# A change to a kernel

A Trainium2 kernel in Tile for eight cores. Each change is traced through the code before it is run; then its result is given, and at the end why.

## The inputs

From the reference program:

~~~python
kernel_name = 'mk_perceiver_d1_seqx_r4_0cb857'
~~~

The reference program's inputs, by name, type and shape, before any split over the cores:

~~~text
x: bfloat16 [128, 32, 256]
ctx_1024: bfloat16 [128, 257, 256]
L0_xattn_Wq: bfloat16 [256, 256]
L0_xattn_Wkv: bfloat16 [256, 512]
L0_attn_Wq: bfloat16 [256, 256]
L0_attn_Wk: bfloat16 [256, 256]
L0_attn_Wv: bfloat16 [256, 256]
L0_ffn_W1: bfloat16 [256, 64]
L0_ffn_b1: bfloat16 [64]
L0_ffn_W2: bfloat16 [64, 8]
L0_ffn_b2: bfloat16 [8]
L0_ffn_Wa: bfloat16 [8, 256, 1024]
L0_ffn_Wb: bfloat16 [8, 1024, 256]
~~~

## The kernel

This version passes the check below. Parts that the changes do not touch are left out, as marked.

~~~python
import math
import concourse.bass as bass
from concourse import mybir
from concourse.kernels.custom_comms.operand import DstId, remote_transfer
from concourse.libnrt import PhysicalAddress, get_dma_mask_from_physical, logical_to_physical_core_id
F32 = mybir.dt.float32
BF = mybir.dt.bfloat16
ACT = mybir.ActivationFunctionType
ALU = mybir.AluOpType
AX = mybir.AxisListType
NB, T, D, KL = 16, 32, 256, 257
NE, DFF = 8, 1024
NSL = 3 * NB
EARLY = 4
SPLIT = 5
GAMMA = 0.96875
ALL = ("core_a", "core_b", "hbm")
def input_shard_spec():
    return {"x": (ALL, None, None), "ctx_1024": (ALL, None, None)}
def kernel(tc, ins, outs):
    nc = tc.nc
    out = outs[0]
    with (
        tc.sbuf_pool(name="const", bufs=1) as cp,
        tc.sbuf_pool(name="main", bufs=1) as mp,
    ):
        ep_cm = tc.sbuf_pool(name="early", bufs=1)
        ep = ep_cm.__enter__()
        def wtile(shape, name):
            return cp.tile(shape, BF, name=name)
        kxd = lambda a: a[:, :].rearrange("(c p) e -> p c e", p=128)
        x_sb = ep.tile([128, 4, D], BF, name="x_sb")
        x_src = ins["x"][:, :, :].rearrange("(tt b) t d -> (b t) tt d", b=4)
        ctxn = ep.tile([128, NB, 2, D], BF, name="ctxn")
        ctxl = ep.tile([4, 4, D], BF, name="ctxl")
# ... lines 36 to 39 left out
        x_tm = ep.tile([128, 4, D], BF, name="x_tm")
        nc.sync.dma_start(out=x_sb[:, 0:2], in_=x_src[:, 0:2])
        nc.scalar.dma_start(out=x_sb[:, 2:4], in_=x_src[:, 2:4])
        nc.sync.dma_start(out=wq_x[:], in_=kxd(ins["L0_xattn_Wq"]))
        nc.scalar.dma_start(out=wkv_x[:, :, 0:D], in_=kxd(ins["L0_xattn_Wkv"])[:, :, 0:D])
        nc.sync.dma_start(out=ctxl[:], in_=ctx[:, 256:257, :].rearrange("(g j) k d -> j g (k d)", j=4))
        for g in range(4):
            for h in range(2):
                bs = slice(4 * g + 2 * h, 4 * g + 2 * h + 2)
                nc.sync.dma_start(out=ctxn[:, bs].rearrange("p b c d -> p b (c d)"), in_=ctx[bs, 0:256, :].rearrange("b (p c) d -> p b (c d)", c=2))
        nc.sync.dma_start(out=wkv_x[:, :, D:2 * D], in_=kxd(ins["L0_xattn_Wkv"])[:, :, D:2 * D])
        nc.sync.dma_start(out=wv_a[:], in_=kxd(ins["L0_attn_Wv"]))
        nc.sync.dma_start(out=x_tm[:], in_=ins["x"][:, :, :].rearrange("b (a q) d -> (b a) q d", a=8))
        nc.sync.dma_start(out=wq_a[:], in_=kxd(ins["L0_attn_Wq"]))
        nc.sync.dma_start(out=wk_a[:], in_=kxd(ins["L0_attn_Wk"]))
        nc.sync.dma_start(out=w1[:], in_=kxd(ins["L0_ffn_W1"]))
        nc.sync.dma_start(out=w2[:], in_=ins["L0_ffn_W2"][:, :])
        nc.sync.dma_start(out=b1[:], in_=ins["L0_ffn_b1"][:].rearrange("(h o) -> h o", o=1))
        nc.sync.dma_start(out=b2[:], in_=ins["L0_ffn_b2"][:].rearrange("(o e) -> o e", o=1))
        wa, wb = [], []
        for e in range(NE):
            wa.append(wtile([128, 2, DFF], f"wa{e}"))
            wb.append(wtile([128, 8, D], f"wb{e}"))
        def load_expert(e):
            return [nc.sync.dma_start(out=wa[e][:], in_=ins["L0_ffn_Wa"][e].rearrange("(c p) f -> p c f", p=128)),
                    nc.sync.dma_start(out=wb[e][:], in_=ins["L0_ffn_Wb"][e].rearrange("(c p) d -> p c d", p=128))]
        for e in range(EARLY):
            load_expert(e)
        PE, SA, DV, PL = (getattr(mybir.EngineType, n) for n in ("PE", "Activation", "DVE", "Pool"))
        man_cm = tc.manual_schedule(engines={PE, SA, DV, PL})
        man_cm.__enter__()
        nc.scalar.preload_act_table_set("exp_and_others")
        zeros = cp.tile([128, 512], BF, name="zeros")
        nc.vector.memset(zeros[:], 0.0)
        identf = cp.tile([128, 128], F32, name="identf")
        nc.gpsimd.memset(identf[:], 0.0)
        nc.gpsimd.affine_select(out=identf[:], in_=identf[:], compare_op=ALU.not_equal, fill=1.0, base=0,
                                pattern=[[-1, 128]], channel_multiplier=1)
        nhalf = cp.tile([128, 4], F32, name="nhalf")
        nc.gpsimd.memset(nhalf[:], -0.5)
        plk = ep.tile([128, 4, 128], BF, name="plk")
        nc.gpsimd.memset(plk[:], 0.0)
        ident = cp.tile([128, 128], BF, name="ident")
        nc.vector.tensor_copy(out=ident[:], in_=identf[:])
        delta = cp.tile([128, T], F32, name="delta")
        nc.vector.tensor_reduce(out=delta[:], in_=identf[:].rearrange("p (j t) -> p t j", t=T), axis=AX.X, op=ALU.add)
        bsel = cp.tile([128, NB], BF, name="bsel")
        t8sel = cp.tile([128, 8], F32, name="t8sel")
        bmask = cp.tile([128, 4], BF, name="bmask")
        with nc.allow_low_precision(reason="0/1 values"):
            nc.vector.tensor_reduce(out=bmask[:], in_=identf[:].rearrange("p (j t) -> p j t", t=T), axis=AX.X, op=ALU.add)
            nc.vector.tensor_reduce(out=bsel[:], in_=identf[:].rearrange("p (b a) -> p b a", b=NB), axis=AX.X, op=ALU.add)
        nc.vector.tensor_reduce(out=t8sel[:], in_=identf[:].rearrange("p (b a) -> p a b", b=NB), axis=AX.X, op=ALU.add)
        def normalise(eng, dst, src, sc_):
            eng.tensor_scalar(out=dst, in0=src, scalar1=sc_[0], scalar2=sc_[1], op0=ALU.subtract, op1=ALU.mult)
        aT = mp.tile([128, 2, 512], BF, name="aT")
        aTt = ep.tile([128, 2, 512], BF, name="aTt")
        xn2 = ep.tile([128, 4, D], BF, name="xn2")
        xn2T = ep.tile([128, 2, 512], BF, name="xn2T")
        dv = mp.tile([128, 4, T], BF, name="dv")
        lp_cm = tc.sbuf_pool(name="ln", bufs=4)
        lp = lp_cm.__enter__()
        psz_cm, psm_cm = tc.psum_pool(name="psZ", bufs=2), tc.psum_pool(name="psM", bufs=2)
        psz, psm = psz_cm.__enter__(), psm_cm.__enter__()
        psx_cm = tc.psum_pool(name="psX", bufs=1)
        psx = psx_cm.__enter__()
        px = [psx.tile([128, 2, D], F32, name=f"px{h}") for h in range(2)]
        ap_cm, psa_cm = tc.sbuf_pool(name="attn", bufs=3), tc.psum_pool(name="psA", bufs=2)
        ap, psa = ap_cm.__enter__(), psa_cm.__enter__()
        def pmm(shape, dt, name):
            return psm.tile(shape, dt, name=name, tag="mm")
        def ppc(shape, dt, name):
            return psa.tile(shape, dt, name=name, tag="pc")
        def dummy(n):
            for i in range(n):
                nc.tensor.matmul(px[i % 2][:].rearrange("p q d -> p (q d)"), lhsT=zeros[:, 0:128], rhs=zeros[:], start=True, stop=True)
        dummy(6)
        st1, mv1, rs1, rp1, rn1 = (lp.tile([128, 4, k], F32, name=f"ln1{i}") for i, k in enumerate((6, 2, 1, 1, 1)))
        nm1 = lp.tile([128, 2], F32, name="nm1")
        xn = ep.tile([128, 4, D], BF, name="xn")
# ... lines 120 to 123 left out
        for g in range(2, 4):
            nc.vector.bn_stats(out=st1[:, g, :], in_=x_sb[:, g, :])
            if g == 2:
                nc.vector.tensor_scalar(out=nm1[:].unsqueeze(2), in0=mv1[:, 0:2, 0:1], scalar1=-1.0, scalar2=None, op0=ALU.mult)
        for g in range(2, 4):
            nc.vector.bn_aggr(out=mv1[:, g, :], in_=st1[:, g, :])
        nc.vector.tensor_scalar(out=rs1[:], in0=mv1[:, :, 1:2], scalar1=1e-5, scalar2=None, op0=ALU.add)
        nc.gpsimd.tensor_tensor(out=rs1[:], in0=rs1[:], in1=nhalf[:].unsqueeze(2), op=ALU.pow)
        nc.gpsimd.tensor_scalar(out=rp1[:], in0=rs1[:], scalar1=1.0 / 16, scalar2=None, op0=ALU.mult)
        nc.gpsimd.tensor_scalar(out=rn1[:], in0=rs1[:], scalar1=-1.0 / 16, scalar2=None, op0=ALU.mult)
        for g in range(2):
            nc.scalar.activation(out=xn[:, g, :], in_=x_sb[:, g, :], func=ACT.Identity, bias=nm1[:, g:g + 1], scale=1.0)
        for g in range(2, 4):
            nc.vector.tensor_scalar(out=xn[:, g, :], in0=x_sb[:, g, :], scalar1=mv1[:, g, 0:1], scalar2=None, op0=ALU.subtract)
        wT = []
        for w, name in ((wq_x, "wqT"), (wkv_x, "wkT")):
            wt = ep.tile([128, 2, D], BF, name=name)
            pt = ppc([128, 2, 2, 128], BF, "pt")
            for ec in range(2):
                for c in range(2):
                    nc.tensor.transpose(pt[:, ec, c, :], w[:, c, 128 * ec:128 * ec + 128], ident[:])
            (nc.scalar.copy if name == "wqT" else nc.vector.tensor_copy)(out=wt[:], in_=pt[:].rearrange("p e c q -> p e (c q)"))
            wT.append(wt)
        dummy(2)
        wqk = ep.tile([128, 2, D], BF, name="wqk")
        pw2 = pmm([128, 2, D], F32, "pw")
        for c in range(2):
            for ec in range(2):
                nc.tensor.matmul(pw2[:, c, :], lhsT=wT[0][:, ec, 128 * c:128 * c + 128], rhs=wT[1][:, ec, :], start=ec == 0, stop=ec == 1)
        nc.scalar.copy(out=wqk[:], in_=pw2[:])
        xnT = ep.tile([128, 2, 512], BF, name="xnT")
        pt = ppc([128, 2, 512], BF, "ptx")
# ... lines 156 to 159 left out
        selrep = cp.tile([128, 16, 128], BF, name="selrep")
        for j in range(4):
            nc.gpsimd.tensor_copy(out=selrep[:, 4 * j:4 * j + 4].rearrange("p q (b a) -> p q b a", a=8),
                                  in_=identf[:, 32 * j:32 * j + 32].rearrange("p (a q) -> p q a", q=4).unsqueeze(2).to_broadcast([128, 4, NB, 8]))
        x2 = mp.tile([128, 4, D], F32, name="x2")
        base = mp.tile([128, 4, D], F32, name="base")
        xn3b = mp.tile([128, 4, D], BF, name="xn3b")
        nreg = mp.tile([1, 4 * NE], mybir.dt.int32, name="nreg")
        s2 = mp.tile([128, 4, 128], BF, name="s2")
        b1f = mp.tile([64, 1], F32, name="b1f")
        p8 = mp.tile([128, NE, 8, NB], BF, name="p8")
        cslot = mp.tile([128, NE], F32, name="cslot")
        lg = mp.tile([128, NE], F32, name="lg")
        msk = mp.tile([128, NE], BF, name="msk")
        mask8 = cp.tile([128, 8, NSL], BF, name="mask8")
        ones16 = cp.tile([128, 128], BF, name="ones16")
        low16 = cp.tile([128, 128], BF, name="low16")
        def constants0():
            nc.gpsimd.tensor_copy(out=mask8[:], in_=t8sel[:].unsqueeze(2).to_broadcast([128, 8, NSL]))
            nc.gpsimd.tensor_copy(out=ones16[:], in_=t8sel[:, 0:1].to_broadcast([128, 128]))
            nc.gpsimd.affine_select(out=low16[:].rearrange("p (b a) -> p b a", a=8), in_=ones16[:].rearrange("p (b a) -> p b a", a=8),
                                    compare_op=ALU.is_gt, fill=0.0, base=0, pattern=[[8, NB], [0, 8]], channel_multiplier=-1)
        iota1 = cp.tile([128, NSL, NE], F32, name="iota1")
        slotpat = cp.tile([128, 8, NB], BF, name="slotpat")
        iota16 = cp.tile([128, 8, NB], F32, name="iota16")
        def constants1():
            nc.gpsimd.iota(iota1[:], pattern=[[1, NSL], [0, NE]], base=1, channel_multiplier=0, allow_small_or_imprecise_dtypes=True)
            nc.gpsimd.iota(iota16[:], pattern=[[0, 8], [1, NB]], base=2, channel_multiplier=0, allow_small_or_imprecise_dtypes=True)
            nc.gpsimd.tensor_tensor(out=iota16[:], in0=iota16[:], in1=mask8[:, :, 0:NB], op=ALU.mult)
            nc.gpsimd.tensor_scalar(out=slotpat[:], in0=iota16[:], scalar1=-1.0, scalar2=None, op0=ALU.add)
        creg = cp.tile([1, 8], mybir.dt.int32, name="creg")
        ntie = cp.tile([128, NE, NE], F32, name="ntie")
        gam = cp.tile([128, T], F32, name="gam")
        ones = cp.tile([128, 128], F32, name="ones")
        one8 = cp.tile([128, NE], F32, name="one8")
        e8 = cp.tile([128, NE], F32, name="e8")
        zT = mp.tile([128, 2, T, 64], BF, name="zT")
        w1f = mp.tile([128, 2, 64], F32, name="w1f")
        w2f = mp.tile([65, NE], F32, name="w2f")
        hr = mp.tile([65, NB, 8], F32, name="hr")
        wp2 = mp.tile([128, 8, 64], F32, name="wp2")
        cm = mp.tile([128, NE], BF, name="cm")
# ... lines 202 to 215 left out
        why = "counts of selected batches: at most 16 each and 48 in all"
        def load(ap, engine, lo, hi):
            _, v = nc.values_load_multi_w_load_instructions(ap, engines=[engine], min_val=lo, max_val=hi,
                                                            skip_runtime_bounds_check_because=why)
            return v
        onesb = cp.tile([128, 128], BF, name="onesb")
        nc.gpsimd.memset(onesb[:], 1.0)
        wvT = ep.tile([128, 2, D], BF, name="wvT")
        wvb0 = ep.tile([128, D], F32, name="wvb0")
        wvb = mp.tile([128, D], F32, name="wvb")
        wvt = mp.tile([128, 1], F32, name="wvt")
# ... lines 227 to 241 left out
        ctxT = ep.tile([128, NB, 2, KL + 1], BF, name="ctxT")
        def last_keys():
            pl_ = pmm([128, 2, NB], BF, "plast")
            for g in range(4):
                for c in range(2):
                    nc.tensor.transpose(pl_[:, c, 4 * g:4 * g + 4], ctxl[:, g, 128 * c:128 * c + 128], ident[0:4, 0:4])
            nc.vector.tensor_copy(out=ctxT[:, :, :, 256], in_=pl_[:].rearrange("p c b -> p b c"))
        def ctx_T(g, jj, engine, pool=ppc):
            pc = pool([128, 2, 2, 256], BF, "pc")
            b0 = 4 * g + 2 * jj
            for j in range(2):
                for c in range(2):
                    for kc in range(2):
                        nc.tensor.transpose(pc[:, j, c, 128 * kc:128 * kc + 128], ctxn[:, b0 + j, kc, 128 * c:128 * c + 128], ident[:])
            (nc.vector.tensor_copy if engine == DV else nc.scalar.copy)(out=ctxT[:, b0:b0 + 2, :, 0:256], in_=pc[:])
        def scores(g):
            sc = scs[g] = psz.tile([128, KL], F32, name="sc", tag="z")
            for c in range(2):
                for j in range(4):
                    nc.tensor.matmul(sc[32 * j:32 * j + 32, :], lhsT=qkT[:, c, 128 * g + 32 * j:128 * g + 32 * j + 32],
                                     rhs=ctxT[:, 4 * g + j, c, 0:KL], start=c == 0, stop=c == 1, tile_position=(0, 32 * j))
        def softmax_a(g):
            nmx = ap.tile([128, 1], F32, name="nmx")
            nc.vector.reduce_max(out=nmx[:], in_=scs[g][:], axis=AX.X)
            nc.vector.tensor_tensor(out=nmx[:], in0=nmx[:], in1=rn1[:, g, :], op=ALU.mult)
            pr = prs[g] = ap.tile([128, KL], BF, name="pr")
            sm = sums[g] = ap.tile([128, 1], F32, name="sm")
            nc.scalar.activation(out=pr[:], in_=scs[g][:], func=ACT.Exp, bias=nmx[:], scale=rp1[:, g, :], accum_out=sm[:])
        def softmax_b(g):
            nc.vector.reciprocal(out=sums[g][:], in_=sums[g][:])
            nc.vector.tensor_scalar(out=prs[g][:], in0=prs[g][:], scalar1=sums[g][:], scalar2=None, op0=ALU.mult)
            nc.vector.tensor_tensor(out=plk[:, g, 0:4], in0=bmask[:], in1=prs[g][:, 256:257].to_broadcast([128, 4]), op=ALU.mult)
        def probs_T(g):
            pp = pmm([128, 3, 128], BF, "pp")
            for kc in range(2):
                nc.tensor.transpose(pp[:, kc, :], prs[g][:, 128 * kc:128 * kc + 128], ident[:])
            nc.tensor.transpose(pp[:, 2, :], plk[:, g, :], ident[:])
            prT = prTs[g] = ap.tile([128, 3, 128], BF, name="prT")
            nc.vector.tensor_copy(out=prT[:], in_=pp[:])
        def attend(g):
            pa = pmm([128, 2, 128], F32, "pa")
            for c in range(2):
                for j in range(4):
                    for kc in range(2):
                        nc.tensor.matmul(pa[:, c, 32 * j:32 * j + 32], lhsT=ctxn[:, 4 * g + j, kc, 128 * c:128 * c + 128],
                                         rhs=prTs[g][:, kc, 32 * j:32 * j + 32], start=c + j + kc == 0, stop=False)
            for c in range(2):
                nc.tensor.matmul(pa[:, c, :], lhsT=ctxl[:, g, 128 * c:128 * c + 128], rhs=prTs[g][0:4, 2, :], start=False, stop=c == 1)
            gs = slice(128 * g, 128 * g + 128)
            nc.scalar.copy(out=aT[:, :, gs], in_=pa[:])
        def reorder(g):
            gs = slice(128 * g, 128 * g + 128)
            nc.gpsimd.tensor_copy(out=aTt[:].rearrange("p c (q x) -> p c q x", q=4)[:, :, :, 32 * g:32 * g + 32],
                                  in_=aT[:, :, gs].rearrange("p c (x q) -> p c q x", q=4))
        ln2 = {}
        def residual(g):
            po = ln2[g] = ppc([128, D], F32, "po") if g < 2 else psz.tile([128, D], F32, name="po", tag="z")
            nc.tensor.matmul(po[:], lhsT=ident[:], rhs=x_sb[:, g, :], start=True, stop=False)
        def project(g):
            po = ln2[g]
            for c in range(2):
                nc.tensor.matmul(po[:], lhsT=aT[:, c, 128 * g:128 * g + 128], rhs=wkv_x[:, c, D:2 * D], start=False, stop=c == 1)
            st, mv, rs, nm, u = (lp.tile([128, k], F32, name=f"ln2{i}") for i, k in enumerate((6, 2, 1, 1, 1)))
            nc.vector.bn_stats(out=st[:], in_=po[:])
            nc.vector.bn_aggr(out=mv[:], in_=st[:])
            nc.vector.tensor_scalar(out=rs[:], in0=mv[:, 1:2], scalar1=1e-5, scalar2=None, op0=ALU.add)
            nc.gpsimd.tensor_tensor(out=rs[:], in0=rs[:], in1=nhalf[:, 0:1], op=ALU.pow)
            ln2[g] = (po, mv[:, 0:1], rs[:], nm[:], u[:])
        def rowsum(g):
            junk = ap.tile([128, D], F32, name="junk")
            nc.vector.tensor_tensor_reduce(out=junk[:], in0=ln2[g][0][:], in1=wvb[:], scale=1.0, scalar=0.0,
                                           op0=ALU.mult, op1=ALU.add, accum_out=ln2[g][4])
        def norm2(g):
            po, mean, rs, nm, u = ln2[g]
            if g < 3:
                nc.gpsimd.tensor_scalar(out=nm, in0=mean, scalar1=rs, scalar2=-1.0, op0=ALU.mult, op1=ALU.mult)
            nc.gpsimd.tensor_scalar(out=dv[:, g, :], in0=delta[:], scalar1=u, scalar2=rs, op0=ALU.mult, op1=ALU.mult)
            if g < 3:
                nc.scalar.activation(out=xn2[:, g, :], in_=po[:], func=ACT.Identity, bias=nm, scale=rs)
            else:
                normalise(nc.vector, xn2[:, g, :], po[:], (mean, rs))
        def xn2_T(g, engine):
            pt = pmm([128, 2, 128], BF, "ptr")
            for c in range(2):
                nc.tensor.transpose(pt[:, c, :], xn2[:, g, 128 * c:128 * c + 128], ident[:])
            dst = xn2T[:].rearrange("p c (q x) -> p c q x", q=4)[:, :, :, 32 * g:32 * g + 32]
            (nc.vector.tensor_copy if engine == DV else nc.scalar.copy)(out=dst, in_=pt[:].rearrange("p c (x q) -> p c q x", q=4))
# ... lines 329 to 331 left out
        qkT = ep.tile([128, 2, 512], BF, name="qkT")
# ... lines 333 to 398 left out
        gmine = mp.tile([128, 2 * T], F32, name="gmine")
        nc.vector.tensor_copy(out=gmine[:], in_=pg[:].rearrange("p c t -> p (c t)"))
        gall = ep.tile([128, 8, 2 * T], F32, name="gall")
        with tc.collective(replica_groups=[list(range(8))], shared_outs=[gall[:]], sems=1) as cc:
            (recv,) = cc.sems
            inc = cc.remote_dma_broadcast_einops(gall[:], gmine[:], remote_sem=recv, repeat="R p f -> S p R f")
            cc.wait_inc(recv, inc, acquire=[gall[:]])
        for e in range(EARLY, NE):
            for dma in load_expert(e):
                tc.add_manual_dep(dma.ins, cc.last_trigger.ins.name,
# ... lines 409 to 411 left out
        for g in range(1, 3):
            xn2_T(g, SA)
        psa_cm.__exit__(None, None, None)
        psb_cm = tc.psum_pool(name="psB", bufs=1)
        ps1 = psb_cm.__enter__()
        constants2()
        nc.gpsimd.tensor_scalar(out=w1f[:], in0=w1[:], scalar1=1.0 / T, scalar2=None, op0=ALU.mult)
        nc.gpsimd.tensor_copy(out=w2f[0:64, :], in_=w2[:])
        nc.gpsimd.tensor_copy(out=w2f[64:65, :], in_=b2[:])
        nc.gpsimd.tensor_copy(out=b1f[:], in_=b1[:])
        xn2_T(3, DV)
        pq2 = [psz.tile([128, 2, D], F32, name="pq2", tag="z") for h in range(2)]
        q2 = ep.tile([128, 4, D], F32, name="q2")
        for q in range(4):
            for c in range(2):
                nc.tensor.matmul(pq2[q // 2][:, q % 2, :], lhsT=xn2T[:, c, 128 * q:128 * q + 128], rhs=wq_a[:, c, :], start=c == 0, stop=c == 1)
            if q % 2:
                nc.scalar.copy(out=q2[:, q - 1:q + 1, :], in_=pq2[q // 2][:])
        for q in range(4):
            for c in range(2):
                nc.tensor.matmul(px[q // 2][:, q % 2, :], lhsT=aTt[:, c, 128 * q:128 * q + 128], rhs=wkv_x[:, c, D:2 * D], start=False, stop=False)
        nc.scalar.preload_act_table_set("gelu_apprx_tanh_and_others")
        if True:
          if True:
            gsum = mp.tile([128, 2, T], BF, name="gsum")
            with nc.allow_low_precision(reason="bf16 matmul operand"):
                nc.vector.tensor_reduce(out=gsum[:].rearrange("p c t -> p (c t)"), in_=gall[:].rearrange("p r f -> p f r"), axis=AX.X, op=ALU.add)
            pm = ps1.tile([128, 2, T], F32, name="pm", tag="pg")
# ... lines 440 to 442 left out
            sTb = mp.tile([128, 2, T], BF, name="sTb")
            with nc.allow_low_precision(reason="bf16 matmul operand"):
                for dc in range(2):
                    nc.vector.tensor_tensor_scan(out=sTb[:, dc, 1:T], data0=gam[:, 1:T], data1=pm[:, dc, 1:T], initial=0.0, op0=ALU.mult, op1=ALU.add)
            nc.vector.tensor_copy(out=sTb[:, :, 0:1], in_=sTb[:, :, 1:2])
            def warm(n):
                for i in range(n):
                    nc.tensor.matmul(pz[i % 2][:], lhsT=zeros[:, 0:128], rhs=zeros[:], start=True, stop=True)
            one_pe, nb_pe, eight_pe, t_pe = load(creg[0:1, 0:4], PE, 1, 512)
            one_sa, nb_sa, _, t_sa, w_sa_, two_sa = load(creg[0:1, 0:6], SA, 1, 512)
            one_dv, nb_dv, _, t_dv = load(creg[0:1, 0:4], DV, 1, 512)
            pS = [pmm([128, 2, T, 8], F32, "pS") for h in range(2)]
            for q in range(4):
                for jj in range(4):
                    nc.tensor.matmul(pS[q // 2][:, q % 2, :, :].rearrange("p t (dc j) -> p j dc t", dc=2)[:, jj], lhsT=selrep[:, 4 * jj + q, :],
                                     rhs=sTb[:], start=True, stop=True)
            st3, mv3, rs3, nm3 = (lp.tile([128, 4, k], F32, name=f"ln3{i}", bufs=1) for i, k in enumerate((6, 2, 1, 1)))
            def product(q):
                pxq = px[q // 2][:, q % 2, :]
                prod = lp.tile([128, D], BF, name="prod")
                nc.vector.tensor_tensor(out=prod[:], in0=q2[:, q, :], in1=pS[q // 2][:, q % 2, :, :].rearrange("p t j -> p (t j)"), op=ALU.mult)
                nc.tensor.matmul(pxq, lhsT=ident[:], rhs=prod[:], start=False, stop=q % 2 == 1)
            def stats(q):
                nc.vector.bn_stats(out=st3[:, q, :], in_=px[q // 2][:, q % 2, :])
            def scale(h):
                qs = slice(2 * h, 2 * h + 2)
                for q in range(2 * h, 2 * h + 2):
                    nc.vector.bn_aggr(out=mv3[:, q, :], in_=st3[:, q, :])
                nc.vector.tensor_scalar(out=rs3[:, qs], in0=mv3[:, qs, 1:2], scalar1=1e-5, scalar2=None, op0=ALU.add)
                nc.gpsimd.tensor_tensor(out=rs3[:, qs], in0=rs3[:, qs], in1=nhalf[:, 0:2].unsqueeze(2), op=ALU.pow)
                nc.vector.tensor_scalar(out=nm3[:, qs], in0=mv3[:, qs, 0:1], scalar1=-1.0, scalar2=None, op0=ALU.mult)
                nc.gpsimd.tensor_tensor(out=nm3[:, qs], in0=nm3[:, qs], in1=rs3[:, qs], op=ALU.mult)
            def norm3(q):
                pxq = px[q // 2][:, q % 2, :]
                if q == 2:
                    normalise(nc.vector, xn3b[:, q, :], pxq, (mv3[:, q, 0:1], rs3[:, q, :]))
                else:
                    nc.scalar.activation(out=xn3b[:, q, :], in_=pxq, func=ACT.Identity, bias=nm3[:, q, :], scale=rs3[:, q, :])
            product(0)
# ... lines 482 to 494 left out
            pz = [psz.tile([128, 512], F32, name=f"pz{c}", tag="z") for c in range(2)]
            pp_ = ps1.tile([128, 2, NB], F32, name="ppool", tag="pg")
# ... lines 497 to 499 left out
            pooled = mp.tile([128, 2, NB], F32, name="pooled")
            nc.vector.tensor_copy(out=pooled[:], in_=pp_[:])
            ph = ps1.tile([64, NB], F32, name="ph", tag="small")
            for c in range(2):
                nc.tensor.matmul(ph[:], lhsT=w1f[:, c, :], rhs=pooled[:, c, :], start=c == 0, stop=c == 1)
            warm(2)
            nc.scalar.activation(out=hr[0:64, :, :], in_=ph[:].unsqueeze(2).to_broadcast([64, NB, 8]), func=ACT.Tanh, bias=b1f[:], scale=1.0)
            for q in range(4):
                nc.scalar.copy(out=x2[:, q, :], in_=px[q // 2][:, q % 2, :])
            for q in range(4):
                nc.gpsimd.tensor_tensor(out=base[:, q, :], in0=xn3b[:, q, :], in1=x2[:, q, :], op=ALU.add)
            pl = ps1.tile([128, NE], F32, name="pl", tag="small")
            nc.tensor.matmul(pl[:], lhsT=hr[:].rearrange("h b a -> h (b a)"), rhs=w2f[:], start=True, stop=True)
            warm(4)
            nc.vector.tensor_copy(out=lg[:], in_=pl[:])
            df = mp.tile([128, NE, NE], F32, name="df")
            nc.vector.tensor_tensor(out=df[:], in0=lg[:].unsqueeze(1).to_broadcast([128, NE, NE]),
                                    in1=lg[:].unsqueeze(2).to_broadcast([128, NE, NE]), op=ALU.subtract)
            nc.vector.tensor_tensor(out=df[:], in0=df[:], in1=ntie[:], op=ALU.is_gt)
            rank = mp.tile([128, NE], F32, name="rank")
            nc.vector.tensor_reduce(out=rank[:], in_=df[:], axis=AX.X, op=ALU.add)
            nc.vector.tensor_scalar(out=msk[:], in0=rank[:], scalar1=2.5, scalar2=None, op0=ALU.is_lt)
            pslot = ps1.tile([128, 4, NE], F32, name="pslot", tag="small")
            nc.tensor.matmul(pslot[:, 1, :], lhsT=ones16[:], rhs=msk[:], start=True, stop=True)
            nc.tensor.matmul(pslot[:, 0, :], lhsT=low16[:], rhs=msk[:], start=True, stop=True)
            nc.vector.tensor_tensor_scan(out=cm[:, 1:NE], data0=one8[:, 1:NE], data1=msk[:, 0:NE - 1], initial=0.0, op0=ALU.mult, op1=ALU.add)
            nreg_v = nreg[:].rearrange("o (e k) -> o e k", k=4)
            nc.vector.tensor_scalar(out=nreg_v[:, :, 1], in0=pslot[0:1, 1, :], scalar1=1.0, scalar2=None, op0=ALU.max)
            nc.vector.tensor_scalar(out=nreg_v[:, :, 0], in0=nreg_v[:, :, 1], scalar1=float(T), scalar2=None, op0=ALU.mult)
            nc.vector.scalar_tensor_tensor(out=cslot[:], in0=pslot[:, 0, :], scalar=1.0, in1=msk[:], op0=ALU.add, op1=ALU.mult)
            def gather_matrix(e):
                nc.vector.tensor_scalar(out=p8[:, e], in0=slotpat[:], scalar1=cslot[:, e:e + 1], scalar2=None, op0=ALU.is_equal)
            gather_matrix(0)
            gather_matrix(1)
            warm(2)
            nc.tensor.matmul(pslot[:, 2, :], lhsT=ones16[:], rhs=cm[:], start=True, stop=True)
            nc.tensor.matmul(pslot[:, 3, :], lhsT=low16[:], rhs=msk[:], start=True, stop=False)
            nc.tensor.matmul(pslot[:, 3, :], lhsT=ones16[:], rhs=cm[:], start=False, stop=True)
            nc.vector.tensor_copy(out=nreg_v[:, :, 2], in_=pslot[0:1, 2, :])
            slotm = mp.tile([128, NE], F32, name="slotm")
            nc.vector.scalar_tensor_tensor(out=slotm[:], in0=pslot[:, 3, :], scalar=1.0, in1=msk[:, :], op0=ALU.add, op1=ALU.mult)
            warm(2)
          nlm = mp.tile([128, 1], F32, name="nlm")
          pe = mp.tile([128, NE], F32, name="pe")
          eqs = mp.tile([128, NSL, NE], F32, name="eqs")
          wsel = mp.tile([128, NE], F32, name="wsel")
          wsum = mp.tile([128, 1], F32, name="wsum")
          weq = mp.tile([128, NSL, NE], F32, name="weq")
          wp1 = mp.tile([128, NSL], F32, name="wp1")
          def weights(step):
            if step == 0:
                nc.vector.tensor_reduce(out=nlm[:], in_=lg[:, :], axis=AX.X, op=ALU.max)
                nc.gpsimd.tensor_scalar(out=pe[:], in0=lg[:, :], scalar1=nlm[:], scalar2=None, op0=ALU.subtract)
                nc.gpsimd.tensor_tensor(out=pe[:], in0=e8[:, :], in1=pe[:], op=ALU.pow)
                nc.vector.tensor_tensor(out=eqs[:], in0=iota1[:], in1=slotm[:].unsqueeze(1).to_broadcast([128, NSL, NE]), op=ALU.is_equal)
            elif step == 1:
                nc.vector.tensor_tensor(out=wsel[:], in0=pe[:], in1=msk[:, :], op=ALU.mult)
                nc.vector.reduce_sum(out=wsum[:], in_=wsel[:], axis=AX.X)
                nc.vector.reciprocal(out=wsum[:], in_=wsum[:])
                nc.vector.tensor_scalar(out=wsel[:], in0=wsel[:], scalar1=wsum[:], scalar2=None, op0=ALU.mult)
                nc.gpsimd.tensor_tensor(out=weq[:], in0=eqs[:], in1=wsel[:].unsqueeze(1).to_broadcast([128, NSL, NE]), op=ALU.mult)
            elif step == 2:
                nc.vector.tensor_reduce(out=wp1[:], in_=weq[:], axis=AX.X, op=ALU.add)
                nc.gpsimd.tensor_tensor(out=wp2[:, :, 0:NSL], in0=mask8[:], in1=wp1[:].unsqueeze(1).to_broadcast([128, 8, NSL]), op=ALU.mult)
          psb_cm.__exit__(None, None, None)
          psx_cm.__exit__(None, None, None)
          ap_cm.__exit__(None, None, None)
          lp_cm.__exit__(None, None, None)
          ep_cm.__exit__(None, None, None)
          wp_cm = tc.sbuf_pool(name="work", bufs=2, reuse_waits="tile")
          wp = wp_cm.__enter__()
          mine = wp.tile([128, 4, D], BF, name="mine", bufs=1)
          every = wp.tile([128, 2, 8, 2, D], BF, name="every", bufs=1)
          nc.gpsimd.memset(every[:], 0.0)
          with tc.psum_pool(name="psC", bufs=2) as ps:
            xgs, hTs, regs, r_t = {}, {}, {}, {}
            def load_counts(e):
                w_pe, n_pe = load(nreg[0:1, 4 * e:4 * e + 2], PE, 1, NB * T)
                w_sa, n_sa = load(nreg[0:1, 4 * e:4 * e + 2], SA, 1, NB * T)
                n_dv, o_dv = load(nreg[0:1, 4 * e + 1:4 * e + 3], DV, 0, NSL)
                r_g, r_w = nc.tensor.shape_register(2 * e), nc.tensor.shape_register(2 * e + 1)
                one, pad = (one_pe, one_pe), [(one_pe, one_pe)] * 2
                nc.tensor.move_shape([r_g, r_w], [[(one_pe, n_pe), (nb_pe, eight_pe), *pad], [(one_pe, w_pe), one, *pad]])
                a_g, a_x, a_h = (nc.scalar.shape_register(3 * e + i) for i in range(3))
                pad = [(one_sa, one_sa)] * 2
                nc.scalar.move_shape([a_g, a_x, a_h], [[(nb_sa, t_sa), (one_sa, n_sa), *pad], [(one_sa, t_sa), (t_sa, n_sa), *pad],
                                                       [(one_sa, w_sa), (w_sa_, two_sa), *pad]])
                d_g, d_x = (nc.vector.shape_register(2 * e + i) for i in range(2))
                pad = [(one_dv, one_dv)] * 2
                nc.vector.move_shape([d_g, d_x], [[(nb_dv, t_dv), (one_dv, n_dv), *pad], [(one_dv, t_dv), (t_dv, n_dv), *pad]])
                regs[e] = (r_g, r_w, a_g, a_x, a_h, d_g, d_x, o_dv)
                if e >= SPLIT:
                    r_t[e] = nc.tensor.shape_register(16 + e)
                    nc.tensor.move_shape([r_t[e]], [[(one_pe, nb_pe), (t_pe, n_pe), (one_pe, one_pe), (one_pe, one_pe)]])
            def gather(e):
                r_g, _, a_g, a_x, _, d_g, d_x, _ = regs[e]
                xg = xgs[e] = wp.tile([128, 2, NB, T], BF, name="xg")
                for c in range(2):
                    pgt = pmm([128, 4, 8, NB], F32, "pgt")
                    for q in range(4):
                        nc.tensor.matmul(pgt[:, q].shape_from_register(r_g), lhsT=xn3b[:, q, 128 * c:128 * c + 128],
                                         rhs=p8[:, e].shape_from_register(r_g), start=True, stop=True)
                    src = pgt[:].rearrange("p q a s -> p s (q a)")
                    if c == 0:
                        nc.vector.tensor_copy(out=xg[:, c].shape_from_register(d_x), in_=src.shape_from_register(d_g))
                    else:
                        nc.scalar.activation(out=xg[:, c].shape_from_register(a_x), in_=src.shape_from_register(a_g), func=ACT.Copy)
            def layer1(e, f2):
                _, r_w, _, _, a_h, _, _, _ = regs[e]
                if f2 == 0:
                    hTs[e] = wp.tile([128, 8, 512], BF, name="hT" if e < SPLIT else f"hT{e}", bufs=None if e < SPLIT else 1)
                ph = ps.tile([128, 2, 512], F32, name="ph2")
                for k in range(2):
                    fc = 2 * f2 + k
                    for c in range(2):
                        nc.tensor.matmul(ph[:, k, :].shape_from_register(r_w), lhsT=wa[e][:, c, 128 * fc:128 * fc + 128],
                                         rhs=xgs[e][:, c].rearrange("p s t -> p (s t)").shape_from_register(r_w), start=c == 0, stop=c == 1)
                nc.scalar.activation(out=hTs[e][:, 2 * f2:2 * f2 + 2, :].shape_from_register(a_h),
                                     in_=ph[:].shape_from_register(a_h), func=ACT.Gelu_apprx_tanh)
            def layer2(e, c, h):
                r_w, o_dv = regs[e][1], regs[e][7]
                for fc in range(4 * h, 4 * h + 4):
                    nc.tensor.matmul(pz[c][:].shape_from_register(r_w), lhsT=wb[e][:, fc, 128 * c:128 * c + 128],
                                     rhs=hTs[e][:, fc, :].shape_from_register(r_w), start=fc == 0, stop=fc == 7)
                if h == 1:
                    nc.vector.tensor_copy(out=zT[:, c, :, bass.ds(o_dv, NB)].rearrange("p t s -> p s t"),
                                          in_=pz[c][:].rearrange("p (s t) -> p s t", t=T))
            load_counts(0)
            gather(0)
            load_counts(1)
            for f2 in range(4):
                layer1(0, f2)
                if f2 == 0:
                    gather_matrix(2)
                    gather(1)
                    gather_matrix(3)
            def layer2_half(e, c, th):
                o_dv, t0 = regs[e][7], 16 * th
                pzv = pz[c][:].rearrange("p (s t) -> p s t", t=T)[:, :, t0:t0 + 16]
                for fc in range(8):
                    nc.tensor.matmul(pzv.shape_from_register(r_t[e]), lhsT=wb[e][:, fc, 128 * c:128 * c + 128],
                                     rhs=hTs[e][:, fc, :].rearrange("p (s t) -> p s t", t=T)[:, :, t0:t0 + 16].shape_from_register(r_t[e]),
                                     start=fc == 0, stop=fc == 7)
                nc.vector.tensor_copy(out=zT[:, c, t0:t0 + 16, bass.ds(o_dv, NB)].rearrange("p t s -> p s t"), in_=pzv)
            zrs = {}
            def unpack(q, engine):
                zr = zrs[q] = wp.tile([128, 4, D], BF, name="zr")
                pzr = pmm([128, 4, D], BF, "pzr")
                for j in range(4):
                    t0 = 8 * q + 2 * j
                    for c in range(2):
                        nc.tensor.transpose(pzr[:, j, 128 * c:128 * c + 128], zT[:, c, t0:t0 + 2, :].rearrange("p t s -> p (t s)"), ident[:])
                (nc.vector.tensor_copy if engine == DV else nc.scalar.copy)(out=zr[:], in_=pzr[:])
            def combine(q):
                pso = ps.tile([128, D], F32, name="pso", tag="ph2")
                for j in range(4):
                    nc.tensor.matmul(pso[:], lhsT=s2[:, j, :], rhs=zrs[q][:, j, :], start=j == 0, stop=j == 3)
                nc.vector.tensor_tensor(out=mine[:, q, :], in0=pso[:], in1=base[:, q, :], op=ALU.add)
            for e in range(NE):
                if e + 2 < NE:
                    load_counts(e + 2)
                for k in range(4):
                    if e + 1 < NE:
                        layer1(e + 1, k)
                    if k == 2 and e + 2 < NE:
                        gather(e + 2)
                        if e + 4 < NE:
                            gather_matrix(e + 4)
                    if e < SPLIT:
                        layer2(e, k // 2, k % 2)
                    elif k % 2:
                        layer2_half(e, k // 2, 0)
                if e < 3:
                    weights(e)
                if e == 3:
                    ps2 = pmm([128, 4, 128], F32, "ps2")
                    for j in range(4):
                        nc.tensor.transpose(ps2[:, j, :], wp2[:, 2 * j:2 * j + 2].rearrange("p a s -> p (a s)"), identf[:])
                    nc.vector.tensor_copy(out=s2[:], in_=ps2[:])
            layer2_half(5, 0, 1)
            layer2_half(5, 1, 1)
            unpack(0, DV)
            layer2_half(6, 0, 1)
            unpack(1, SA)
            layer2_half(6, 1, 1)
            combine(0)
            layer2_half(7, 0, 1)
            combine(1)
            layer2_half(7, 1, 1)
            unpack(2, DV)
            unpack(3, SA)
            combine(2)
            combine(3)
          man_cm.__exit__(None, None, None)
        CHIP = 8
        def outv(r0, r1, th):
            return out[16 * r0:16 * r1, :, :].rearrange("(r b) (a h q) d -> h (b a) r (q d)", b=NB, a=8, h=2)[th]
        with tc.collective(replica_groups=[list(range(CHIP))], shared_outs=[every[:]], sems=2) as cc:
            for arm in tc.SwitchCoreId([mybir.EngineType.Pool], n=256):
                rank = arm.logical % CHIP
                phys = [logical_to_physical_core_id(arm.logical - rank + r, arm.node_id_4, trn_type="TRN2") for r in range(CHIP)]
                masks = [get_dma_mask_from_physical(phys[r], phys[0]) for r in range(CHIP)]
                if rank:
                    root = PhysicalAddress.from_phys(phys[0])
                    for th in range(2):
                        cc.remote_dma_fused([remote_transfer(
                            dst_ids=[DstId(rid=root.rid, pnc=root.pnc)], dma_engine_mask=masks[rank], remote_sem=cc.sems[th].sem,
                            src=mine[:, 2 * th:2 * th + 2, :].rearrange("p q d -> p (q d)"),
                            dst=every[:, th, rank, :, :].rearrange("p q d -> p (q d)"))])
                else:
                    cc.wait_entry_barrier(synchronizes=[every[:]])
                    for th in range(2):
                        cc.wait_inc(cc.sems[th], sum(m.bit_count() for m in masks[1:]), acquire=[every[:, th, 1:CHIP]])
        def put(th):
            for i, r in enumerate((1, 3, 5)):
                n = 2 if r < 5 else 3
                (nc.scalar if i == 1 else nc.sync).dma_start(out=outv(r, r + n, th), in_=every[:, th, r:r + n].rearrange("p r q d -> p r (q d)"))
        with tc.manual_schedule(engines={SA, mybir.EngineType.SP}):
            nc.scalar.dma_start(out=outv(0, 1, 0), in_=mine[:, 0:2, :].rearrange("p q d -> p (q d)").unsqueeze(1))
            put(0)
            nc.scalar.dma_start(out=outv(0, 1, 1), in_=mine[:, 2:4, :].rearrange("p q d -> p (q d)").unsqueeze(1))
            put(1)
        psm_cm.__exit__(None, None, None)
        psz_cm.__exit__(None, None, None)
        wp_cm.__exit__(None, None, None)
~~~

## The check

Each version is built for the chip and then run in the instruction-level simulator with its race detector on. The run must end, and the outputs must be finite and agree with the reference within bounds. A version can fail by a data race, a semaphore race, a deadlock, NaN or inf, wrong values, a read of memory that it has not written, or a refusal by the build. The simulator fills memory that was never written with NaN and refuses most reads of bytes that still belong to an earlier tile. Tile gives a tile its slot at its first write; tiles of one tag take their slots in the order in which the code first writes them, while other ready work may be reordered; a deadlock over slots is found when the kernel is built. The race detector takes semaphore waits and drains, with what follows from them, as order. Queue order serves between TensorE's matmuls and transposes, except in the row-tile case below; on another engine it does not order a compute instruction's write after an earlier compute instruction's read, whatever the distance. It also counts as data races, when nothing orders them, two engines on one PSUM bank and 32-partition quadrant, reads included; two matmuls from different row tiles of one tiling mode into one bank and quadrant; and two Pool instructions in which different Q7 cores both read or both write the same 16 partitions, the cores being counted from each operand's start partition. A wait on an engine's compute instruction covers its earlier compute instructions. Most reads of SBUF or PSUM bytes last written under another tensor's name are refused, padding included.

## Change 1, to the kernel above

~~~diff
--- before.py
+++ after.py
@@ -12,7 +12,8 @@
 NE, DFF = 8, 1024
 NSL = 3 * NB
 EARLY = 4
-SPLIT = 5
+SPLIT = 4
+PIECES = [(0, 16), (16, 8), (24, 8)]
 GAMMA = 0.96875
 ALL = ("core_a", "core_b", "hbm")
 def input_shard_spec():
@@ -569,10 +570,10 @@
           wp_cm = tc.sbuf_pool(name="work", bufs=2, reuse_waits="tile")
           wp = wp_cm.__enter__()
           mine = wp.tile([128, 4, D], BF, name="mine", bufs=1)
-          every = wp.tile([128, 2, 8, 2, D], BF, name="every", bufs=1)
+          every = wp.tile([128, 8, 4, D], BF, name="every", bufs=1)
           nc.gpsimd.memset(every[:], 0.0)
           with tc.psum_pool(name="psC", bufs=2) as ps:
-            xgs, hTs, regs, r_t = {}, {}, {}, {}
+            xgs, hTs, regs, r_t, r_q = {}, {}, {}, {}, {}
             def load_counts(e):
                 w_pe, n_pe = load(nreg[0:1, 4 * e:4 * e + 2], PE, 1, NB * T)
                 w_sa, n_sa = load(nreg[0:1, 4 * e:4 * e + 2], SA, 1, NB * T)
@@ -589,8 +590,9 @@
                 nc.vector.move_shape([d_g, d_x], [[(nb_dv, t_dv), (one_dv, n_dv), *pad], [(one_dv, t_dv), (t_dv, n_dv), *pad]])
                 regs[e] = (r_g, r_w, a_g, a_x, a_h, d_g, d_x, o_dv)
                 if e >= SPLIT:
-                    r_t[e] = nc.tensor.shape_register(16 + e)
-                    nc.tensor.move_shape([r_t[e]], [[(one_pe, nb_pe), (t_pe, n_pe), (one_pe, one_pe), (one_pe, one_pe)]])
+                    r_t[e] = nc.tensor.shape_register(16 + e - SPLIT)
+                    r_q[e] = nc.tensor.shape_register(16 + NE - 2 * SPLIT + e)
+                    nc.tensor.move_shape([r_t[e], r_q[e]], [[(one_pe, k), (t_pe, n_pe), (one_pe, one_pe), (one_pe, one_pe)] for k in (nb_pe, eight_pe)])
             def gather(e):
                 r_g, _, a_g, a_x, _, d_g, d_x, _ = regs[e]
                 xg = xgs[e] = wp.tile([128, 2, NB, T], BF, name="xg")
@@ -633,14 +635,27 @@
                     gather_matrix(2)
                     gather(1)
                     gather_matrix(3)
-            def layer2_half(e, c, th):
-                o_dv, t0 = regs[e][7], 16 * th
-                pzv = pz[c][:].rearrange("p (s t) -> p s t", t=T)[:, :, t0:t0 + 16]
-                for fc in range(8):
-                    nc.tensor.matmul(pzv.shape_from_register(r_t[e]), lhsT=wb[e][:, fc, 128 * c:128 * c + 128],
-                                     rhs=hTs[e][:, fc, :].rearrange("p (s t) -> p s t", t=T)[:, :, t0:t0 + 16].shape_from_register(r_t[e]),
-                                     start=fc == 0, stop=fc == 7)
-                nc.vector.tensor_copy(out=zT[:, c, t0:t0 + 16, bass.ds(o_dv, NB)].rearrange("p t s -> p s t"), in_=pzv)
+            def layer2_piece(e, piece, pzs, cs):
+                o_dv, (t0, tn) = regs[e][7], PIECES[piece]
+                reg = (r_q if piece else r_t)[e]
+                for c in cs:
+                    for fc in range(8):
+                        nc.tensor.matmul(pzs[c].rearrange("p (s t) -> p s t", t=T)[:, :, t0:t0 + tn].shape_from_register(reg),
+                                         lhsT=wb[e][:, fc, 128 * c:128 * c + 128],
+                                         rhs=hTs[e][:, fc, :].rearrange("p (s t) -> p s t", t=T)[:, :, t0:t0 + tn].shape_from_register(reg),
+                                         start=fc == 0, stop=fc == 7)
+            def first_piece(e, c):
+                layer2_piece(e, 0, [z[:] for z in pz], [c])
+                t0, tn = PIECES[0]
+                nc.vector.tensor_copy(out=zT[:, c, t0:t0 + tn, bass.ds(regs[e][7], NB)].rearrange("p t s -> p s t"),
+                                      in_=pz[c][:].rearrange("p (s t) -> p s t", t=T)[:, :, t0:t0 + tn])
+            def late_piece(e, piece):
+                pzt = late[len(late_n) % 2]
+                late_n.append(e)
+                layer2_piece(e, piece, [pzt[:, 0, :], pzt[:, 1, :]], [0, 1])
+                t0, tn = PIECES[piece]
+                nc.vector.tensor_copy(out=zT[:, :, t0:t0 + tn, bass.ds(regs[e][7], NB)].rearrange("p c t s -> p c s t"),
+                                      in_=pzt[:].rearrange("p c (s t) -> p c s t", t=T)[:, :, :, t0:t0 + tn])
             zrs = {}
             def unpack(q, engine):
                 zr = zrs[q] = wp.tile([128, 4, D], BF, name="zr")
@@ -649,9 +664,11 @@
                     t0 = 8 * q + 2 * j
                     for c in range(2):
                         nc.tensor.transpose(pzr[:, j, 128 * c:128 * c + 128], zT[:, c, t0:t0 + 2, :].rearrange("p t s -> p (t s)"), ident[:])
-                (nc.vector.tensor_copy if engine == DV else nc.scalar.copy)(out=zr[:], in_=pzr[:])
+                for j, en in ((0, DV), (2, SA)) if engine is None else ((0, engine),):
+                    js = slice(j, j + 2) if engine is None else slice(0, 4)
+                    (nc.vector.tensor_copy if en == DV else nc.scalar.copy)(out=zr[:, js], in_=pzr[:, js])
             def combine(q):
-                pso = ps.tile([128, D], F32, name="pso", tag="ph2")
+                pso = psz.tile([128, D], F32, name="pso", tag="z")
                 for j in range(4):
                     nc.tensor.matmul(pso[:], lhsT=s2[:, j, :], rhs=zrs[q][:, j, :], start=j == 0, stop=j == 3)
                 nc.vector.tensor_tensor(out=mine[:, q, :], in0=pso[:], in1=base[:, q, :], op=ALU.add)
@@ -668,7 +685,7 @@
                     if e < SPLIT:
                         layer2(e, k // 2, k % 2)
                     elif k % 2:
-                        layer2_half(e, k // 2, 0)
+                        first_piece(e, k // 2) if e < NE - 1 else None
                 if e < 3:
                     weights(e)
                 if e == 3:
@@ -676,49 +693,54 @@
                     for j in range(4):
                         nc.tensor.transpose(ps2[:, j, :], wp2[:, 2 * j:2 * j + 2].rearrange("p a s -> p (a s)"), identf[:])
                     nc.vector.tensor_copy(out=s2[:], in_=ps2[:])
-            layer2_half(5, 0, 1)
-            layer2_half(5, 1, 1)
+            late, late_n = [ps.tile([128, 2, 512], F32, name="pzt", tag="ph2") for _ in range(2)], []
+            for i in range(4):
+                nc.tensor.matmul(late[i // 2][:, i % 2, :].rearrange("p (s t) -> p s t", t=T)[:, :, 16:T], lhsT=zeros[:, 0:128],
+                                 rhs=zeros[:, 0:256], start=True, stop=True)
+            late_piece(4, 1)
+            first_piece(7, 0)
+            first_piece(7, 1)
+            late_piece(5, 1)
             unpack(0, DV)
-            layer2_half(6, 0, 1)
+            late_piece(6, 1)
             unpack(1, SA)
-            layer2_half(6, 1, 1)
+            late_piece(7, 1)
             combine(0)
-            layer2_half(7, 0, 1)
+            late_piece(4, 2)
             combine(1)
-            layer2_half(7, 1, 1)
-            unpack(2, DV)
-            unpack(3, SA)
+            unpack(2, None)
+            late_piece(5, 2)
+            late_piece(6, 2)
             combine(2)
+            late_piece(7, 2)
+            unpack(3, None)
             combine(3)
           man_cm.__exit__(None, None, None)
         CHIP = 8
-        def outv(r0, r1, th):
-            return out[16 * r0:16 * r1, :, :].rearrange("(r b) (a h q) d -> h (b a) r (q d)", b=NB, a=8, h=2)[th]
-        with tc.collective(replica_groups=[list(range(CHIP))], shared_outs=[every[:]], sems=2) as cc:
+        SENDS = [(0, 2), (2, 1), (3, 1)]
+        def outv(r0, r1, q0, n):
+            return out[16 * r0:16 * r1, :, :].rearrange("(r b) (a q) d -> (b a) r q d", b=NB, a=8)[:, :, q0:q0 + n, :]
+        with tc.collective(replica_groups=[list(range(CHIP))], shared_outs=[every[:]], sems=len(SENDS)) as cc:
             for arm in tc.SwitchCoreId([mybir.EngineType.Pool], n=256):
                 rank = arm.logical % CHIP
                 phys = [logical_to_physical_core_id(arm.logical - rank + r, arm.node_id_4, trn_type="TRN2") for r in range(CHIP)]
                 masks = [get_dma_mask_from_physical(phys[r], phys[0]) for r in range(CHIP)]
                 if rank:
                     root = PhysicalAddress.from_phys(phys[0])
-                    for th in range(2):
+                    for i, (q0, n) in enumerate(SENDS):
                         cc.remote_dma_fused([remote_transfer(
-                            dst_ids=[DstId(rid=root.rid, pnc=root.pnc)], dma_engine_mask=masks[rank], remote_sem=cc.sems[th].sem,
-                            src=mine[:, 2 * th:2 * th + 2, :].rearrange("p q d -> p (q d)"),
-                            dst=every[:, th, rank, :, :].rearrange("p q d -> p (q d)"))])
+                            dst_ids=[DstId(rid=root.rid, pnc=root.pnc)], dma_engine_mask=masks[rank], remote_sem=cc.sems[i].sem,
+                            src=mine[:, q0:q0 + n, :].rearrange("p q d -> p (q d)"),
+                            dst=every[:, rank, q0:q0 + n, :].rearrange("p q d -> p (q d)"))])
                 else:
                     cc.wait_entry_barrier(synchronizes=[every[:]])
-                    for th in range(2):
-                        cc.wait_inc(cc.sems[th], sum(m.bit_count() for m in masks[1:]), acquire=[every[:, th, 1:CHIP]])
-        def put(th):
-            for i, r in enumerate((1, 3, 5)):
-                n = 2 if r < 5 else 3
-                (nc.scalar if i == 1 else nc.sync).dma_start(out=outv(r, r + n, th), in_=every[:, th, r:r + n].rearrange("p r q d -> p r (q d)"))
+                    for i, (q0, n) in enumerate(SENDS):
+                        cc.wait_inc(cc.sems[i], sum(m.bit_count() for m in masks[1:]), acquire=[every[:, 1:CHIP, q0:q0 + n]])
         with tc.manual_schedule(engines={SA, mybir.EngineType.SP}):
-            nc.scalar.dma_start(out=outv(0, 1, 0), in_=mine[:, 0:2, :].rearrange("p q d -> p (q d)").unsqueeze(1))
-            put(0)
-            nc.scalar.dma_start(out=outv(0, 1, 1), in_=mine[:, 2:4, :].rearrange("p q d -> p (q d)").unsqueeze(1))
-            put(1)
+            for i, (q0, n) in enumerate(SENDS):
+                nc.scalar.dma_start(out=outv(0, 1, q0, n), in_=mine[:, q0:q0 + n, :].unsqueeze(1))
+                for r0, r1, eng in ((1, 4, nc.sync), (4, 8, nc.scalar)):
+                    eng.dma_start(out=outv(r0, r1, q0, n), in_=every[:, r0:r1, q0:q0 + n])
         psm_cm.__exit__(None, None, None)
         psz_cm.__exit__(None, None, None)
         wp_cm.__exit__(None, None, None)
~~~

### Trace

1. Hunks in order.
- Constants: `SPLIT` becomes 4; `PIECES` is (0,16), (16,8), (24,8).
- `every` becomes [128,8,4,256] BF; dict `r_q` is added.
- `load_counts`: PE shape registers `r_t`, `r_q`.
- `layer2_half` becomes `layer2_piece`, `first_piece` and `late_piece`; these touch `pz`, the new `late` tiles (tag "ph2") and `zT`.
- `unpack` with None splits its copy over DVE and ACT; `combine` puts `pso` on psZ tag "z".
- Loop: `first_piece` for e of 4 to 6. Tail: two `late` tiles, four zero matmuls, new order.
- Output: three sends, three semaphores, new `outv`, three DMAs per send.

2. Shape registers on PE. `r_g`, `r_w` use 0 to 15. `r_t[e]` is 16+e-4, so 16..19 for e=4..7. `r_q[e]` is 16+8-8+e, so 20..23. There is no overlap, and the old code already reached 23. The patterns are (1,16),(32,n) and (1,8),(32,n). `eight_pe` already serves as the count 8 in `r_g`.

3. SBUF. `hT4` leaves the "hT" tag, which keeps two slots, so 8 KiB is added. Work pool: `mine` 2, `every` 16, `xg` 4, `hT` 16, `hT4`..`hT7` 32, `zr` 4, giving 74 KiB. `wa` and `wb` take 64 KiB, and the visible main tiles about 31 KiB. With roughly 15 KiB of other constants, that is near 184 KiB against about 208, and the early pool is closed. Some constants are not printed, but the margin exceeds 20 KiB.

4. Does `hT4` survive? It is written at e=3 by `layer1(4,k)` and last read in `late_piece(4, 2)`. Its own name with bufs=1 gives it a private slot. Experts 0..3 share two slots in order, as before. Layer 1 writes n*32 columns, and the pieces read n rows of 32, so nothing unwritten is read.

5. Ring of "ph2" in psC, bufs 2. Each [128,2,512] F32 tile is 4 KiB, or two banks; psC has four banks, psM two, psZ two, eight in all. The last `ph2` is `layer1(7,3)`, at e=6. `late[0]` and `late[1]` are first written by the zero matmuls i=0,1 and i=2,3, in that order, after the gelu reads that free the slots. No later tile takes the tag, because `combine` moved away. No cycle arises.

6. `pso` on tag "z". The two slots belong to `pz[0]` and `pz[1]`, whose last accesses are `first_piece(7, 0)` and `first_piece(7, 1)`. Both precede `combine(0)` in the PE and DVE streams. `pso` 0 takes the first slot, 1 the second, and 2 waits for the DVE add of 0, already issued earlier. No wait points forward.

7. Is every byte of `pzt` that the copy reads written? The copy for piece 1 reads all 16 slots at t 16..23, while the matmuls write only n slots. Initialisation writes `[:, :, 16:T]`, 16 slots of 16 columns, in each of four banks with `rhs=zeros[:, 0:256]`. That covers pieces 1 and 2; t 0..15 is never read. A later `start=fc == 0` clears bits over the 2 KiB bank, not data, according to the Trainium skill's PSUM page. The tails therefore hold zeros or old finite products.

8. Is that zero matmul legal? Output is 16 by 16 free elements, rhs is flat 256; the counts agree, below the 512 limit and inside one bank. The dimension lists differ, which no printed matmul shows. The hardware streams 256 columns either way; the Trainium skill does not say that the builder compares lists. This remains a small build risk.

9. Alternation in `late_piece`: calls (4,1)→0, (5,1)→1, (6,1)→0, (7,1)→1, (4,2)→0, (5,2)→1, (6,2)→0, (7,2)→1. When (6,1) overwrites `late[0]`, the copy of (4,1) must be done; it is the same tile, and Tile tracks that write after read. Inside a call, c=0 and c=1 are separate banks, so the `start` of one cannot clear the other's bits. Each group of eight closes before another opens in its bank.

10. Tail overwrite in `zT`. Each expert writes a 16-wide window at o, with o(e+1)=o(e)+count, so ascending order is needed per token range. For t 0..15: 0..3 in full, 4,5,6 in the loop, 7 in the tail. For t 16..23: 4,5,6,7. For t 24..31: 4,5,6,7. All ascend. The largest o is 48, and 48+16=64 fits.

11. Do the unpacks see complete tokens? q=0 and q=1 read t 0..15, after both `first_piece(7, c)`. q=2 reads 16..23, after `late_piece(7, 1)`; q=3 reads 24..31, after `late_piece(7, 2)`. The later pieces write other tokens. `zrs[2]` reuses the slot of `zrs[0]`, read by `combine(0)` earlier; `zrs[3]` follows `combine(1)`.

12. New DVE copy: out [128,2,16,8] and in [128,2,16,8], both ordered c, s, t. Three free dimensions already occur in the copy of `xn2_T`, and the gelu reads two banks at once. Output is SBUF bf16, so the PSUM write rule is not touched.

13. `unpack(2, None)`: `pzr` is 4*256*2 = 2 KiB, one bank, with DVE reading j 0..1 and ACT j 2..3. A DVE read beside an ACT read in one bank and quadrant would be a collision. Are they ordered? Tile's bank tracker serialises any same-bank pair of two engines within a tensor, and `pzr` is one tensor. The two copies run one after the other. They write disjoint halves of `zr`, and `combine` needs both.

14. Sends. Each root semaphore receives one transfer per nonroot rank, and the wait is the sum of mask bits over ranks 1..7. Three transfers use three semaphores `cc.sems[i]`, so no increment can satisfy another wait. `mine[:, q0:q0+n]` and `every[:, rank, q0:q0+n]` are both n*256 elements. (0,2), (2,1), (3,1) cover q 0..3.

15. Output DMAs. `outv` gives [128, r, n, 256] with token 4a+q; the old form gave 4a+2h+q, the same mapping. Ranks 1..3 and 4..7 cover the rest, rank 0 comes from `mine`. Reads of `every[:, r0:r1, q0:q0+n]` follow the matching `acquire=[every[:, 1:CHIP, q0:q0+n]]`. Later sends land in other q columns. If interleaved regions are tracked coarsely, that only adds waits. The memset covers `every` on nonroot cores.

16. Unseen lines: `constants2` and the initialisation of `zT` are not printed in full; the diff does not change the bytes they must supply.

17. Weighing: no fault is met. The riskiest new accesses are the full-width copies from `late`, closed by the zero matmuls over `16:T`, and the two-engine read of `pzr`, closed by bank serialisation. The residual doubt is the builder's view of the 16x16 output against a flat rhs. The forecast is a pass.

Verdict before the run: it passes the check (chance of passing: 79 in 100).

### Result

The version passed the check.

## Why change 1 passed

A near version read memory that it had not written, or went out of bounds:

~~~text
concourse.bass_interp.WorkerFailure: Worker process crashed during simulation: 1 (exit code 1), 2 (exit code 1), 3 (exit code 1), 4 (exit code 1), 5 (exit code 1), 6 (exit code 1), 7 (exit code 1), 8 (exit code 1)
Worker 1 raised RuntimeError: Attempt to read data for psum tensor pzt_1555 (id: 101) accessed memory that's potentially conflicting with
- px0_203 (line 107, id: 1)
- px1_204 (line 107, id: 2)
- ph2_1083 (line 613, id: 62)
- ph2_1243 (line 613, 
~~~

From that version to this one:

~~~diff
--- before.py
+++ after.py
@@ -651,5 +651,6 @@
                                       in_=pz[c][:].rearrange("p (s t) -> p s t", t=T)[:, :, t0:t0 + tn])
             def late_piece(e, piece):
-                pzt = ps.tile([128, 2, 512], F32, name="pzt", tag="ph2")
+                pzt = late[len(late_n) % 2]
+                late_n.append(e)
                 layer2_piece(e, piece, [pzt[:, 0, :], pzt[:, 1, :]], [0, 1])
                 t0, tn = PIECES[piece]
@@ -693,4 +694,8 @@
                         nc.tensor.transpose(ps2[:, j, :], wp2[:, 2 * j:2 * j + 2].rearrange("p a s -> p (a s)"), identf[:])
                     nc.vector.tensor_copy(out=s2[:], in_=ps2[:])
+            late, late_n = [ps.tile([128, 2, 512], F32, name="pzt", tag="ph2") for _ in range(2)], []
+            for i in range(4):
+                nc.tensor.matmul(late[i // 2][:, i % 2, :].rearrange("p (s t) -> p s t", t=T)[:, :, 16:T], lhsT=zeros[:, 0:128],
+                                 rhs=zeros[:, 0:256], start=True, stop=True)
             late_piece(4, 1)
             first_piece(7, 0)
~~~

The most fragile place is the copy in `late_piece`. It reads all 16 slots of `pzt[:]` over the piece's 8 tokens, while the matmuls under `shape_from_register(reg)` write only n slots, n being known only at run time.

The deciding rule comes from the stated check: most reads of bytes last written under another tensor's name are refused.

The near version made a fresh `pzt = ps.tile(...)` in each call. Slots past n then still belonged to earlier owners, and the message says so: a read of `pzt_1555` conflicts with `px0_203`, `px1_204` and two `ph2` tensors. The part of the message shown does not name the reading instruction, but the DVE copy in `late_piece` is the only instruction in the code that reads `pzt`.

The passing version makes two tiles once and writes `[:, :, 16:T]` in all four banks with `rhs=zeros[:, 0:256]`, 16 slots by 16 tokens. `PIECES[1]` and `PIECES[2]` read exactly tokens 16 to 31. `late[len(late_n) % 2]` gives each tile four of the eight calls without a new owner. A later `start` clears `has_written` bits, not data, by the PSUM page, so the fill stays readable beyond n. Columns from slots past n land in `zT` and the next expert's window overwrites them, or they lie beyond the last count.

`pz` had the same partial writes before the change; there `warm` filled all 512 columns of the same two tiles.

On a chip. No chip run of this version is shown, and a pass in the simulator leaves that open.

The trace in hindsight. The forecast was right. Step 7 decided it: full-width read, n slots written, zero fill over `16:T`; step 9's alternation, four calls per tile, keeps that fill under one name. Recounted: work pool 2+16+4+16+32+4 = 74 KiB, shape registers 16 to 23, four psC banks, largest window end 48+16 = 64. The result settles step 8's doubt: the build takes a 16 by 16 output against a flat `rhs` of 256. Step 13's shared bank of `pzr` drew no race report. Step 3 estimated unprinted constants, and step 16 left `constants2` and the start of `zT` open. Step 7 did not spell out that a new tile per call would leave the unwritten slots with their earlier owners.

To carry over. When matmuls of run-time width fill a PSUM tile that is then copied at full width, check that every copied column was once written under that same tile, and that the tile is not allocated anew between the fill and the copy.
